# # Key-row load moved behind the parameter loads and digit preparation behind the degree count, with a small PSUM write added to each counting batch

A Trainium2 kernel in raw Bass, reviewed for correctness before it was run.

## The reference

~~~python
import numpy as np
import jax
import jax.numpy as jnp
def _softmax(x, axis=-1):
    return jax.nn.softmax(x, axis=axis)
def _gelu(x):
    return jax.nn.gelu(x, approximate=True)
def _silu(x):
    return jax.nn.silu(x)
def _sigmoid(x):
    return jax.nn.sigmoid(x)
def _layernorm(x, axis=-1, eps=1e-05):
    m = jnp.mean(x, axis=axis, keepdims=True)
    v = jnp.var(x, axis=axis, keepdims=True)
    return (x - m) / jnp.sqrt(v + eps)
def _scatter_add(tgt, idx, src, axis=0):
    return tgt.at[idx].add(src)
def _segment_sum(src, seg, n):
    return jax.ops.segment_sum(src, seg, n)
kernel_name = 'mk_gnn_preln_d2_gnn_r8_0a64fb'
def setup_inputs(seed: int=0):
    np.random.seed(seed)
    _w = jnp.asarray
    def _rec_inputs():
        import jax
        import jax.numpy as jnp
        _gk = jax.random.key(seed)
        x = -0.0005121 + 1.001 * jax.random.normal(jax.random.fold_in(_gk, 1), (12500, 32), jnp.float32)
        _s = jax.random.randint(jax.random.fold_in(_gk, 2), (100000,), 0, 12500, jnp.int32)
        _d = jax.random.randint(jax.random.fold_in(_gk, 3), (100000,), 0, 12500, jnp.int32)
        _loop = jnp.arange(12500, dtype=jnp.int32)
        src = jnp.concatenate([_s, _d, _loop])
        dst = jnp.concatenate([_d, _s, _loop])
        _o = jnp.argsort(dst, stable=True)
        src = src[_o]
        dst = dst[_o]
        edge_attr_32 = 0.000216709 + 1.00012 * jax.random.normal(jax.random.fold_in(_gk, 12), (212500, 32), jnp.float32)
        edge_attr_4 = 0.000714719 + 1.00021 * jax.random.normal(jax.random.fold_in(_gk, 13), (212500, 4), jnp.float32)
        return (x, src, dst, edge_attr_32, edge_attr_4)
    x, src, dst, edge_attr_32, edge_attr_4 = _rec_inputs()
    def _L0_gnn_setup():
        import jax, jax.numpy as jnp
        import numpy as np
        N_NODES = 12500
        key = jax.random.key(seed)
        k1, k2, k3, k4 = jax.random.split(key, 4)
        features = jax.random.normal(k1, (N_NODES, 32), dtype=jnp.float32)
        src = jax.random.randint(k2, (200000,), 0, N_NODES, dtype=jnp.int64)
        dst = jax.random.randint(k3, (200000,), 0, N_NODES, dtype=jnp.int64)
        weight = jax.random.normal(k4, (32, 32), dtype=jnp.float32) * (1.0 / np.sqrt(32.0))
        bias = jnp.zeros((32,), dtype=jnp.float32)
        return {'features': features, 'src': src, 'dst': dst, 'weight': weight, 'bias': bias}
    _L0_gnn_all = _L0_gnn_setup()
    _L0_gnn_in = {k: v for k, v in _L0_gnn_all.items() if k in ('weight', 'bias')}
    del _L0_gnn_all
    def _L1_gnn_setup():
        import jax, jax.numpy as jnp
        import numpy as np
        MUL = 8
        N_NODES = 12500
        N_EDGES = 100000
        EDGE_DIM = 32
        MLP_DIM = 64
        W_NUMEL = 4 * MUL * MUL
        ALPHA = 0.25
        C110 = 1.0 / np.sqrt(3.0)
        SI_SCALE = 1.0 / np.sqrt(MUL)
        key = jax.random.key(seed)
        ks = jax.random.split(key, 10)
        node_attr = jax.random.normal(ks[0], (N_NODES, 4 * MUL), dtype=jnp.float32)
        edge_index = jax.random.randint(ks[1], (2, N_EDGES), 0, N_NODES, dtype=jnp.int64)
        edge_sh = jax.random.normal(ks[2], (N_EDGES, 4), dtype=jnp.float32)
        edge_feat = jax.random.normal(ks[3], (N_EDGES, EDGE_DIM), dtype=jnp.float32)
        W1 = jax.random.normal(ks[4], (EDGE_DIM, MLP_DIM), dtype=jnp.float32) / np.sqrt(EDGE_DIM)
        b1 = jnp.zeros((MLP_DIM,), dtype=jnp.float32)
        W2 = jax.random.normal(ks[5], (MLP_DIM, W_NUMEL), dtype=jnp.float32) / np.sqrt(MLP_DIM)
        b2 = jnp.zeros((W_NUMEL,), dtype=jnp.float32)
        si_w0 = jax.random.normal(ks[6], (MUL, MUL), dtype=jnp.float32)
        si_w1 = jax.random.normal(ks[7], (MUL, MUL), dtype=jnp.float32)
        return {'node_attr': node_attr, 'edge_index': edge_index, 'edge_sh': edge_sh, 'edge_feat': edge_feat, 'W1': W1, 'b1': b1, 'W2': W2, 'b2': b2, 'si_w0': si_w0, 'si_w1': si_w1}
    _L1_gnn_all = _L1_gnn_setup()
    _L1_gnn_in = {k: v for k, v in _L1_gnn_all.items() if k in ('W1', 'b1', 'W2', 'b2', 'si_w0', 'si_w1')}
    del _L1_gnn_all
    return {'x': x, 'src': src, 'dst': dst, 'edge_attr_32': edge_attr_32, 'edge_attr_4': edge_attr_4, 'L0_gnn_weight': _L0_gnn_in['weight'], 'L0_gnn_bias': _L0_gnn_in['bias'], 'L1_gnn_W1': _L1_gnn_in['W1'], 'L1_gnn_b1': _L1_gnn_in['b1'], 'L1_gnn_W2': _L1_gnn_in['W2'], 'L1_gnn_b2': _L1_gnn_in['b2'], 'L1_gnn_si_w0': _L1_gnn_in['si_w0'], 'L1_gnn_si_w1': _L1_gnn_in['si_w1']}
def reference(x, src, dst, edge_attr_32, edge_attr_4, L0_gnn_weight, L0_gnn_bias, L1_gnn_W1, L1_gnn_b1, L1_gnn_W2, L1_gnn_b2, L1_gnn_si_w0, L1_gnn_si_w1):
    import jax
    import jax.numpy as jnp
    def _L0_gnn_ref(features, src, dst, weight, bias):
        import jax, jax.numpy as jnp
        import numpy as np
        N_NODES = 12500
        n = features.shape[0]
        ones = jnp.ones(src.shape[0], dtype=features.dtype)
        deg_out = jax.ops.segment_sum(ones, src, num_segments=n)
        deg_in = jax.ops.segment_sum(ones, dst, num_segments=n)
        norm_src = jax.lax.rsqrt(jnp.maximum(deg_out, 1.0))
        norm_dst = jax.lax.rsqrt(jnp.maximum(deg_in, 1.0))
        h = features * norm_src[:, None]
        msgs = h[src]
        agg = jax.ops.segment_sum(msgs, dst, num_segments=n)
        agg = agg * norm_dst[:, None]
        out = agg @ weight + bias
        return jax.nn.relu(out)
    def _L1_gnn_ref(node_attr, edge_index, edge_sh, edge_feat, W1, b1, W2, b2, si_w0, si_w1):
        import jax, jax.numpy as jnp
        import numpy as np
        MUL = 8
        N_NODES = 12500
        N_EDGES = 100000
        EDGE_DIM = 32
        MLP_DIM = 64
        W_NUMEL = 4 * MUL * MUL
        ALPHA = 0.25
        C110 = 1.0 / np.sqrt(3.0)
        SI_SCALE = 1.0 / np.sqrt(MUL)
        n = node_attr.shape[0]
        e = edge_sh.shape[0]
        h = jax.nn.relu(edge_feat @ W1 + b1)
        w = (h @ W2 + b2).reshape(e, 4, MUL, MUL)
        w_000, w_011, w_101, w_110 = (w[:, 0], w[:, 1], w[:, 2], w[:, 3])
        s = node_attr[:, :MUL]
        v = node_attr[:, MUL:].reshape(n, MUL, 3)
        src, dst = (edge_index[0], edge_index[1])
        s_e = s[src]
        v_e = v[src]
        sh0 = edge_sh[:, 0]
        sh1 = edge_sh[:, 1:4]
        m0 = ALPHA * (jnp.einsum('ei,eio->eo', s_e * sh0[:, None], w_000) + C110 * jnp.einsum('eim,em,eio->eo', v_e, sh1, w_110))
        m1 = ALPHA * (jnp.einsum('ei,em,eio->eom', s_e, sh1, w_011) + jnp.einsum('eim,eio->eom', v_e * sh0[:, None, None], w_101))
        out0 = jax.ops.segment_sum(m0, dst, num_segments=n)
        out1 = jax.ops.segment_sum(m1.reshape(e, MUL * 3), dst, num_segments=n).reshape(n, MUL, 3)
        out0 = out0 + SI_SCALE * (s @ si_w0)
        out1 = out1 + SI_SCALE * jnp.einsum('nim,io->nom', v, si_w1)
        return jnp.concatenate([out0, out1.reshape(n, MUL * 3)], axis=-1)
    edge_index = jnp.stack([src, dst])
    h = jnp.maximum(_layernorm(x, axis=-1), 0.0)
    x = x + _L0_gnn_ref(h, src, dst, L0_gnn_weight, L0_gnn_bias)
    h = jnp.maximum(_layernorm(x, axis=-1), 0.0)
    x = x + _L1_gnn_ref(h, edge_index, edge_attr_4, edge_attr_32, L1_gnn_W1, L1_gnn_b1, L1_gnn_W2, L1_gnn_b2, L1_gnn_si_w0, L1_gnn_si_w1)
    return x
_drawn_inputs = setup_inputs
def setup_inputs(seed=0):
    import zlib
    import numpy as np
    out = dict(_drawn_inputs(seed))
    spreads = {'L0_gnn_bias': (0.0, 0.1), 'L1_gnn_b1': (0.0, 0.1), 'L1_gnn_b2': (0.0, 0.1)}
    factors = {}
    for name, (base, spread) in spreads.items():
        noise = np.random.default_rng([zlib.crc32(name.encode()), seed]).standard_normal(out[name].shape)
        drawn = base * np.exp(spread * noise) if base else spread * noise
        out[name] = jnp.asarray(drawn.astype(out[name].dtype))
    for name, factor in factors.items():
        out[name] = (out[name] * factor).astype(out[name].dtype)
    return out
~~~

## The kernel before

This version passed the check below.

Parts that the change does not touch are left out, as marked.

~~~python
from contextlib import ExitStack
import numpy as np
import concourse.bass as bass
from concourse import mybir
ALU = mybir.AluOpType
ACT = mybir.ActivationFunctionType
F32 = mybir.dt.float32
BF16 = mybir.dt.bfloat16
I32 = mybir.dt.int32
AX = mybir.AxisListType.X
P = 128
N_NODES, N_EDGES = 12500, 212500
FEAT, HID, MUL = 32, 64, 8
BR = 4
BLOCK = P * BR
BLOCKS = -(-N_NODES // BLOCK)
NR = BLOCKS * BR
NODES = P * NR
BR_LOG, BLOCK_LOG = BR.bit_length() - 1, BLOCK.bit_length() - 1
TILES = 8
CHUNK = TILES * P
RING = 4
CHUNKS = -(-N_EDGES // (CHUNK * RING)) * RING
ITERS = CHUNKS // RING
WIN = 68
ACC_W = NODES + WIN
EARLY = 28
EARLY_ITERS = EARLY // RING
A_ITERS = EARLY // 2
A_UNITS = A_ITERS * (RING + 2)
REG_ITERS = ITERS - EARLY_ITERS
UNITS = ((0, 0), (0, 1), (1, 0), (0, 2), (0, 3), (1, 1))
LOOK = 1
N_PARAMS = 7 + RING
EPS = 1e-5
ALPHA, C110, SI_SCALE = 0.25, 1.0 / np.sqrt(3.0), 1.0 / np.sqrt(float(MUL))
HB = 16
QUAD = 4
QUADS = HB // QUAD
HBATCH = CHUNKS * TILES // HB
TABLE_PARTS = 5
PART_BLOCKS = BLOCKS // TABLE_PARTS
EARLY_LINKS = 5
CENTRED = 4
MID_LINKS = 16
SUMMED = 6 * MUL
MW = SUMMED + 3 * MUL
GROUP = 16
GROUP_LOG = GROUP.bit_length() - 1
GROUPS = -(-NODES // (P * GROUP))
MADE = TILES - 1
LAST_TILES = -(-(N_EDGES - (CHUNKS - 1) * CHUNK) // P)
PLAIN = 2
BESIDE_MADE = (0, 2)
M_BESIDE = 2 * (A_ITERS - PLAIN)
M_ALL = M_BESIDE + RING * (REG_ITERS - A_ITERS) - 1
def gnn_program(nc, x_rows, src_all, src_chunks, src_rows, dst_all, dst_chunks, edge_t, sh_chunks,
                w_l0, b_l0, w1, b1, w2, skip_w, sel, ident_in, out):
    assert EARLY % RING == 0 and REG_ITERS > A_ITERS + 1
    assert BLOCKS % TABLE_PARTS == 0
    assert TILES // 2 < LAST_TILES <= MADE
    assert CHUNKS % (2 * HB // TILES) == 0 and CHUNKS % 2 == 0
    with ExitStack() as ctx:
        def sb(name, shape, dt=F32):
            return ctx.enter_context(nc.sbuf_tensor(name, shape, dt))
        def sem(name):
            return ctx.enter_context(nc.semaphore(name))
        table1 = nc.dram_tensor("table1", [NODES, FEAT], F32).ap()
        table2 = nc.dram_tensor("table2", [NODES, FEAT], F32).ap()
        bounds = nc.dram_tensor("bounds", [2, CHUNKS], F32).ap()
        key_rows = nc.dram_tensor("key_rows", [CHUNKS, P], F32).ap()
        ps = ctx.enter_context(nc.psum_tensor("ps", [P, 8, 512], F32))
        W_BANK, R_BANK, H_BANK, S_BANK = 0, 2, 4, 6
        KEY_BANK = H_BANK + 1
# ... lines 75 to 111 left out
        T_ALL = CHUNKS * TILES
# ... lines 113 to 129 left out
        early_src = ef[:, :].bitcast(I32)
        early_digit = ps[:, W_BANK:W_BANK + 2, :].rearrange("p b e -> p (b e)").bitcast(I32)
        early_sel = flat_b[:, CHUNK:CHUNK + TILES * NR].rearrange("p (t r) -> p t r", r=NR)
        early_p = hid[:, :, :].rearrange("p b e -> p (b e)")
# ... lines 134 to 140 left out
        o += FEAT * GROUP
        iota_r_ps = ps[:, KEY_BANK, P:P + NR]
        keys = flat_a[:, o:o + RING * P].rearrange("p (j e) -> p j e", e=P)
        assert o + RING * P <= 2 * TILES * P
        assert (P + NR) * QUAD <= 2 * o
        PIECE = GROUPS * GROUP * FEAT // A_ITERS
# ... lines 147 to 155 left out
        flat_q = q[:, :, :, :, :, :].rearrange("p b h g t i -> p (b h g t i)")
        key_i = flat_q[0:CHUNKS // 2, 0:2 * P].bitcast(I32).rearrange("q (s e) -> q s e", s=2)
        key_f = flat_q[0:CHUNKS // 2, 2 * P:4 * P].rearrange("q (s e) -> q s e", s=2)
        early_g = flat_q[:, 0:TILES * (FEAT + 1)].rearrange("p (t f) -> p t f", f=FEAT + 1)
        later_w = 2 * CHUNKS
        later = early_r_all[0:1, 0:2 * later_w].rearrange("a (b c) -> a b c", b=2)
        early_norm = ps[:, KEY_BANK, 2 * P:2 * P + TILES]
        early_mean = ps[:, KEY_BANK, 2 * P + TILES:2 * P + 2 * TILES]
        early_x = flat_q[:, TILES * (FEAT + 3):TILES * (2 * FEAT + 3)].rearrange("p (t f) -> p t f", f=FEAT)
        src_loaded, dst_loaded, dstc_loaded, x_loaded, par_loaded = (
# ... lines 166 to 189 left out
        key_ready, source_ready, rows_psum, chosen_ready, row_made = (
            sem(n) for n in ("key_ready", "source_ready", "rows_psum", "chosen_ready", "row_made"))
        src_tiles_in, digits_made, key_rows_out = sem("src_tiles_in"), sem("digits_made"), sem("key_rows_out")
        whole_clear, whole_in, split_ready = sem("whole_clear"), sem("whole_in"), sem("split_ready")
        split_chain, split_step = sem("split_chain"), sem("split_step")
# ... lines 195 to 209 left out
        fin_ready, out_ready, out_stored = sem("fin_ready"), sem("out_ready"), sem("out_stored")
        def by_block(dram):
            return dram.rearrange("(b p r) f -> p b r f", p=P, r=BR)
        def blocks_of(tile):
            return tile[:, :, :].rearrange("p (b r) f -> p b r f", r=BR)
        def wait(eng, s, value):
            if not isinstance(value, int) or value > 0:
                eng.wait_ge(s, value)
        def over_iterations(eng, body):
            body(0)
            with eng.Fori(1, ITERS - 1) as i:
                body(i)
            body(ITERS - 1)
        def final_blocks(eng, c):
            return eng.value_load(row_i[0:1, 2, bass.ds(c, 1)], min_val=0, max_val=BLOCKS - 1)
        def next_block(eng, done, final, finish):
            with eng.If(final > eng.snap(done, min_val=0, max_val=BLOCKS)):
                finish(eng.snap(done, min_val=0, max_val=BLOCKS - 1))
                eng.reg_add(done, done, 1)
        def other_blocks(eng, done, finish):
            with eng.Fori(eng.snap(done, min_val=0, max_val=BLOCKS - 1), BLOCKS) as b:
                finish(nc.s_assert_within(b, min_val=0, max_val=BLOCKS - 1))
        def counter(eng, name):
            reg = eng.alloc_register(name)
            eng.reg_mov(reg, 0)
            return reg
        def ef_of(j):
            return ef[64 * (j % 2):64 * (j % 2) + 64, 512 * (j // 2):512 * (j // 2) + 512]
        def by_column(staged):
            return staged.rearrange("f (p r) -> f r p", r=BR)
        def block_rows(dram, b):
            return by_block(dram)[:, bass.ds(b, 1), :, :].rearrange("p b r f -> p (b r) f")
        def block_columns(tile, b):
            return tile[:, bass.ds(b * BR, BR), :]
        assert BLOCK <= CHUNK and BLOCK <= NR * FEAT
        staged1 = ef[0:FEAT + 1, 0:BLOCK]
        flat_hn = hn[:, :, :].rearrange("p r f -> p (r f)")
        staged2 = flat_hn[:, 0:BLOCK]
        mid_ps = ps[:, W_BANK, 0:BR * (FEAT + 1)].rearrange("p (r f) -> p r f", f=FEAT + 1)
        fin_ps = ps[:, S_BANK, 256:256 + BR * FEAT].rearrange("p (r f) -> p r f", f=FEAT)
        GATH = 16 * TILES
        def is_last(i, j, iterations):
            return isinstance(i, int) and i == iterations - 1 and j == RING - 1
        def landed1(i, stage, j):
            before = GATH * (EARLY_ITERS + PLAIN)
            per = 16 * MADE if j in BESIDE_MADE else GATH
            if stage == "plain":
                return GATH * i + GATH * (EARLY_ITERS + 1)
            if stage == "beside":
                return per * i + (before - per * (PLAIN - 1))
            skipped = 16 * (MADE - LAST_TILES) if is_last(i, j, REG_ITERS) else 0
            return 16 * MADE * i + (before + per * (A_ITERS - PLAIN) - 16 * MADE * (A_ITERS - 1) - skipped)
        def landed2(i, j):
            skipped = 16 * (TILES - LAST_TILES) if is_last(i, j, ITERS) else 0
            return GATH * i + (landed1(REG_ITERS - 1, "alone", j) + GATH - skipped)
        def half_tiles(c, h):
            return min(4, tiles_of(c) - 4 * h)
        def tiles_of(c):
            return LAST_TILES if isinstance(c, int) and c == CHUNKS - 1 else TILES
        def number(i, j):
            return RING * i + (j + M_BESIDE - RING * A_ITERS)
        def beside_number(i, j):
            return 2 * i + (j // 2 - 2 * PLAIN)
        def key_load(i, j):
            return i - (PLAIN if j in BESIDE_MADE else A_ITERS)
        w_ps = [ps[:, W_BANK + 2 * b:W_BANK + 2 * b + 2, :].rearrange("p b (u w) -> p (b u) w", w=256)
                for b in range(2)]
        block = ctx.enter_context(nc.Block())
        @block.sync
        def _(sp):
            for j in range(RING):
                sp.dma_start(idx[:, j, :], src_chunks[j]).then_inc(idx_in[j], 16)
                if j == 0:
                    sp.dma_start(blocks_of(x), by_block(x_rows)).then_inc(x_loaded, 16)
            sp.dma_start(src_i, src_all).then_inc(src_loaded, 16)
            sp.dma_start(key_i, src_rows[:, MADE * P:].rearrange("(q s) e -> q s e", s=2)).then_inc(src_tiles_in, 16)
            sp.dma_start(dst_c, dst_chunks.rearrange("(q s) e -> q s e", s=2)).then_inc(dstc_loaded, 16)
            sp.dma_start(dst_i, dst_all).then_inc(dst_loaded, 16)
            sp.dma_start(w_l0_s[:, :], w_l0).then_inc(par_loaded, 16)
            sp.dma_start(b_l0_s[:, :], b_l0.to_broadcast([P, FEAT])).then_inc(par_loaded, 16)
            for j in range(RING):
                sp.dma_start(w1_s[32 * j:32 * j + 32, :], w1).then_inc(par_loaded, 16)
            sp.dma_start(b1_s[:, :], b1).then_inc(par_loaded, 16)
            sp.wait_ge(params_clear, 1)
            sp.dma_start(w2_s[0:HID + 1, :], w2).then_inc(par_loaded, 16)
            sp.dma_start(sel_s[0:96, :], sel).then_inc(par_loaded, 16)
            sp.dma_start(sel_s[96:P, :], skip_w).then_inc(par_loaded, 16)
            sp.dma_start(ident[:, :], ident_in).then_inc(par_loaded, 16)
            def load0(i):
                for j in range(RING):
                    sp.wait_ge(gathered[j], GATH * (i + 1))
                    sp.dma_start(idx[:, j, :], load_from(src_chunks, RING * i + RING + j)).then_inc(idx_in[j], 16)
            def load_key(c, j):
                row = key_rows[c:c + 1, :] if isinstance(c, int) else key_rows[bass.ds(c, 1), :]
                sp.dma_start(keys[:, j, :], row.to_broadcast([P, P])).then_inc(keys_in[j], 16)
            def load1(i, stage):
                for j in range(RING):
                    sp.wait_ge(gathered[j], landed1(i, stage, j))
                    sp.dma_start(idx[:, j, :], load_from(src_chunks, RING * i + (EARLY + RING + j))).then_inc(idx_in[j], 16)
                    if stage == "alone" or stage == "beside" and j in BESIDE_MADE:
                        sp.wait_ge(key_ready, (number(i, j) if stage == "alone" else beside_number(i, j)) + 1)
                        load_key(RING * i + (EARLY + RING + j), j)
            def load_from(dram, c):
                return dram[c] if isinstance(c, int) else dram[bass.ds(c, 1)].rearrange("a p k -> (a p) k")
            with sp.Fori(0, EARLY_ITERS - 1) as i:
                load0(i)
            sp.dma_start(early_src, src_rows[0:1, :].to_broadcast([P, CHUNK])).then_inc(early_src_in, 16)
            load0(EARLY_ITERS - 1)
            sp.wait_ge(bounds_done, 2)
            for k in range(2):
                sp.dma_start(bounds[k:k + 1, :].rearrange("a (q s) -> (a q) s", s=2), mm_c[:, k, :]).then_inc(bounds_out, 16)
            sp.wait_ge(digits_made, 1)
            sp.dma_start(key_rows.rearrange("(q s) e -> q s e", s=2), key_f).then_inc(key_rows_out, 16)
            sp.wait_ge(bounds_out, 32)
            for k in range(2):
                sp.dma_start(bound[:, k, :], bounds[k:k + 1, :].to_broadcast([P, CHUNKS])).then_inc(bounds_in, 16)
            sp.wait_ge(whole_clear, 1)
            sp.wait_ge(table1_out, 16 * TABLE_PARTS)
            full = GROUPS - 1
            sp.dma_start(whole[:, 0:full, :], table1[0:full * P * GROUP, :].rearrange(
                "(k p b) f -> p k (b f)", p=P, b=GROUP)).then_inc(whole_in, 16)
            sp.dma_start(whole[0:(NODES - full * P * GROUP) // GROUP, full, :], table1[full * P * GROUP:, :].rearrange(
                "(p b) f -> p (b f)", b=GROUP)).then_inc(whole_in, 16)
            sp.wait_ge(key_rows_out, 16)
            for j in range(RING):
                load_key(EARLY + RING * (PLAIN if j in BESIDE_MADE else A_ITERS) + j, j)
            for i in range(PLAIN):
                load1(i, "plain")
            with sp.Fori(PLAIN, A_ITERS) as i:
                load1(i, "beside")
            with sp.Fori(A_ITERS, REG_ITERS - 1) as i:
                load1(i, "alone")
            for j in range(RING):
                sp.wait_ge(gathered[j], landed1(REG_ITERS - 1, "alone", j))
                sp.dma_start(idx[:, j, :], src_chunks[j]).then_inc(idx_in[j], 16)
                sp.dma_start(sh[:, j, :, :], sh_chunks[j].rearrange("p (t d) -> p t d", d=4)).then_inc(sh_in[j], 16)
            sp.wait_ge(mid_ready, BLOCKS)
            for j in range(RING):
                sp.dma_start(ef_of(j), edge_t[j]).then_inc(ef_in[j], 16)
            sp.wait_ge(rows_ready, 1)
            blocks2 = counter(sp, "sp_blocks2")
            def store(b):
                sp.wait_ge(out_ready, b + 1)
                sp.dma_start(block_rows(out, b), block_columns(xc, b)).then_inc(out_stored, 16)
            with sp.Fori(0, ITERS - 1) as i:
                final = final_blocks(sp, RING * i + (LOOK - 1))
                for j in range(RING):
                    c = RING * i + j
                    sp.wait_ge(hidden_psum, 2 * c + 2)
                    sp.dma_start(ef_of(j), load_from(edge_t, c + RING)).then_inc(ef_in[j], 16)
                    sp.wait_ge(gathered[j], landed2(i, j))
                    sp.dma_start(idx[:, j, :], load_from(src_chunks, c + RING)).then_inc(idx_in[j], 16)
                    sp.wait_ge(messages_ready, c + 1)
                    sp.dma_start(sh[:, j, :, :].rearrange("p t d -> p (t d)"),
                                 load_from(sh_chunks, c + RING)).then_inc(sh_in[j], 16)
                next_block(sp, blocks2, final, store)
            next_block(sp, blocks2, final_blocks(sp, RING * (ITERS - 1) + (LOOK - 1)), store)
            other_blocks(sp, blocks2, store)
            sp.wait_ge(out_stored, 16 * BLOCKS)
        @block.gpsimd
        def _(pool):
            pool.iota(iota_all[:, :], [[1, P]], base=0, channel_multiplier=0,
                      allow_small_or_imprecise_dtypes=True).then_inc(iota_done, 1)
            pool.iota(part[:, :], [[1, 1]], base=0, channel_multiplier=1,
# ... lines 374 to 400 left out
            with pool.Fori(PLAIN - 1, A_ITERS - 1) as i:
                gather(i, table1, i + (EARLY_ITERS + 1), beside(i), lambda j: MADE if j in BESIDE_MADE else TILES)
            gather(A_ITERS - 1, table1, A_ITERS + EARLY_ITERS, beside(A_ITERS - 1), lambda j: MADE)
            last = REG_ITERS - A_ITERS - 2
            with pool.Fori(0, last) as i:
                gather(i, table1, i + (EARLY_ITERS + 1 + A_ITERS), alone(i), lambda j: MADE)
            gather(last, table1, ITERS - 1, alone(last), lambda j: LAST_TILES if j == RING - 1 else MADE)
            pool.wait_ge(table2_out, 16 * BLOCKS)
            over_iterations(pool, lambda i: gather(
# ... lines 410 to 412 left out
        def _(act):
# ... lines 414 to 459 left out
            def next_sources(e):
                act.wait_ge(early_digits, e + 1)
                row = src_rows[e + 1:e + 2, :] if isinstance(e, int) else src_rows[bass.ds(e + 1, 1), :]
                act.dma_start(early_src, row.to_broadcast([P, CHUNK])).then_inc(early_src_in, 16)
            def distances(c, b):
# ... lines 465 to 548 left out
            for n in range(-(-NR // 4)):
                k = min(4, NR - 4 * n)
                act.wait_ge(turned, n + 1)
                dest = acc_a[96:P, bass.ds(4 * n // BR * BLOCK, BLOCK)].rearrange(
                    "f (p r) -> f r p", r=BR)[:, 4 * n % BR:4 * n % BR + k, :]
                act.activation(dest, ps[0:32, S_BANK + n % 2, 0:128 * k].rearrange("f (r p) -> f r p", p=P),
                               ACT.Copy).then_inc(turned_used, 1)
            def relu(i, j, h):
                if isinstance(i, int) and i >= ITERS:
                    return
                act.wait_ge(hidden_psum, 2 * (RING * i + j) + h + 1)
                act.activation(hid[0:HID, h, :], ps[0:HID, H_BANK + h, :], ACT.Relu,
                               bias=b1_s[:, 0:1]).then_inc(hidden_ready, 1)
            def coefs(i, j):
# ... lines 563 to 598 left out
        def _(pe):
            windows = [counter(pe, f"pe_windows{k}") for k in range(2)]
            deg = ps[:, H_BANK, 0:NR]
            pe.wait_ge(zero_ready, 1)
            pe.matmul(deg, zero_b, zero_b[:, 0:NR], start=True, stop=False, skip_group_check=True)
# ... lines 604 to 615 left out
            def segment_sums(oh, rows, b, done, tiles):
                for t in range(tiles):
                    r = rows(t)
                    mm = pe.matmul(ps[0:r.shape[1], S_BANK + b, 0:WIN], r, oh(t),
                                   start=(t == 0), stop=(t == tiles - 1))
                mm.then_inc(done, 1)
# ... lines 622 to 631 left out
            def early_norms(e):
                pe.wait_ge(early_p_ready, e + 1)
                for t in range(TILES):
                    mm = pe.matmul(ps[:, W_BANK + t // 4, NR * (t % 4):NR * (t % 4 + 1)],
                                   early_p[:, P * t:P * (t + 1)], norm_src[:, :], start=True, stop=True)
                mm.then_inc(early_norm_psum, 1)
            def source_rows(m, b, chosen_before):
# ... lines 639 to 642 left out
                for k in range(GROUPS):
                    for n in range(3):
                        mm = pe.matmul(ps[:, R_BANK + b, :], source[:, b, k, :], split[n][:, k, :],
                                       start=(k == 0 and n == 0), stop=(k == GROUPS - 1 and n == 2))
                mm.then_inc(rows_psum, 1)
# ... lines 648 to 698 left out
            for n in range(-(-NR // 4)):
                wait(pe, turned_used, n - 1)
                for r in range(4 * n, min(NR, 4 * n + 4)):
                    k = (r - 4 * n) * P
                    mm = pe.transpose(ps[0:32, S_BANK + n % 2, k:k + P], hn[:, r, :], ident[:, :])
                mm.then_inc(turned, 1)
            def half(i, j, ahead):
# ... lines 706 to 709 left out
            def hidden(i, j):
# ... lines 711 to 715 left out
                for at in (0, 256):
                    for h in range(2):
                        row = 64 * (j % 2) + 32 * h
                        mm = pe.matmul(ps[0:HID, H_BANK + h, at:at + 256], w1_s[row:row + 32, :],
                                       ef[row:row + 32, 512 * (j // 2) + at:512 * (j // 2) + at + 256], start=True,
                                       stop=True, tile_position=(row, 0))
# ... lines 722 to 729 left out
                    mm = pe.matmul(w_ps[h][:, t, :], hid[:, h, P * t:P * t + P], w2_s[:, :], start=True, stop=True)
                mm.then_inc(weights_ready, 1)
            def messages_of(b):
                return lambda t: msgs[:, b, t, :]
            def layer2(i):
                for j in range(RING):
                    c = RING * i + j
                    b = j % 2
                    weights(*half(i, j, 2))
                    weights(*half(i, j, 3))
                    hidden(i + (j + 2) // RING, (j + 2) % RING)
                    pe.wait_ge(onehot2_ready, c + 1)
                    pe.wait_ge(messages_ready, c + 1)
                    wait(pe, added2, c - 1)
                    window_sums(c, messages_of(b), b, seg2_done, 1)
                    if j == LOOK:
                        next_block(pe, blocks2, final_blocks(pe, RING * i + (LOOK - 1)), out_block)
            hidden(0, 0)
            pe.wait_ge(weights_scaled, 1)
            weights(0, 0, 0)
            weights(0, 0, 1)
            hidden(0, 1)
            pe.wait_ge(turned_used, -(-NR // 4))
            blocks2 = counter(pe, "pe_blocks2")
            def out_block(b):
                pe.wait_ge(fin_go, b + 1)
                for r in range(BR):
                    mm = pe.matmul(fin_ps[:, r, :], by_column(staged2)[:, r, :], sel_s[:, :],
                                   start=True, stop=True)
                mm.then_inc(fin_ready, 1)
            over_iterations(pe, layer2)
            other_blocks(pe, blocks2, out_block)
        @block.vector
        def _(dve):
            extra = dve.alloc_register("dve_extra")
            sums = [counter(dve, f"dve_sums{k}") for k in range(2)]
            dve.sem_inc(opened[0], 1)
            dve.sem_inc(opened[1], 1)
            copied = dve.alloc_register("dve_copied")
            dve.reg_mov(extra, 0)
            dve.reg_mov(copied, 0)
            chain = [0]
            def link(ins):
                chain[0] += 1
                ins.then_inc(dve_chain, 1)
                dve.wait_ge(dve_chain, chain[0])
            def rows(ap, n):
                return ap[:, :, None].to_broadcast([P, NR, n])
            def inverse_root(y, number, times_v, link):
                n = y.shape[1]
                dve.sem_inc(root_asked, 1)
                dve.wait_ge(root_given, number)
                t = stat[:, 0, 0:n]
                link(dve.reciprocal(y, root[:, 0:n]))
                link(dve.scalar_tensor_tensor(out=t, in0=y, scalar=-0.5, in1=y, op0=ALU.mult, op1=ALU.mult))
                link(times_v(t))
                link(dve.scalar_tensor_tensor(out=y, in0=t, scalar=1.5, in1=y, op0=ALU.add, op1=ALU.mult))
            dve.memset(zero[:, :], 0.0).then_inc(zero_made, 1)
            dve.memset(one[:, :], 1.0).then_inc(zero_made, 1)
            dve.memset(w2_s[:, :], 0.0).then_inc(params_clear, 1)
            dve.memset(zero_b, 0.0).then_inc(zero_ready, 1)
            link(dve.memset(g[:, :, :, FEAT:FEAT + 1], 1.0))
            link(dve.memset(eps[:, :], EPS))
            dve.wait_ge(iota_done, 2)
            for iota, m in ((iota_p, P), (iota_r, NR)):
                link(dve.tensor_copy(iota, iota_all[:, 0:m, None].to_broadcast([P, m, QUAD])))
            dve.wait_ge(src_loaded, 16)
            link(dve.tensor_scalar(src_p, src_i, BR_LOG, P - 1, ALU.logical_shift_right, ALU.bitwise_and))
            link(dve.tensor_scalar(src_b, src_i, BLOCK_LOG, BR_LOG, ALU.logical_shift_right,
                                   ALU.logical_shift_left))
            link(dve.scalar_tensor_tensor(out=src_r, in0=src_i, scalar=BR - 1, in1=src_b,
                                          op0=ALU.bitwise_and, op1=ALU.bitwise_or))
            link(dve.tensor_scalar(low_i, src_i.rearrange("p (c t) -> p c t", t=TILES)[:, :, MADE],
                                   GROUP - 1, None, ALU.bitwise_and))
            link(dve.tensor_copy(low[:, :], low_i))
            dve.wait_ge(src_tiles_in, 16)
            link(dve.tensor_scalar(key_i, key_i, GROUP_LOG, None, ALU.logical_shift_right))
            dve.tensor_copy(key_f, key_i).then_inc(digits_made, 1)
            for k in range(GROUPS):
                link(dve.tensor_scalar(first[:, k:k + 1], part[:, :], float(P * k), None, ALU.add))
            link(dve.tensor_copy(dig_p, src_p))
            link(dve.tensor_copy(dig_r, src_r))
            def count(i):
                for b in range(2):
                    n = 2 * i + b
                    wait(dve, hist_used, n - 1)
                    for iota, dig, oh, m in ((iota_p, dig_p, oh_p, P), (iota_r, dig_r, oh_r, NR)):
                        for k in range(QUADS):
                            ins = dve.tensor_tensor(
                                oh[:, b, k, :, :], iota,
                                dig[:, None, bass.ds(n * HB + k * QUAD, QUAD)].to_broadcast([P, m, QUAD]),
                                ALU.is_equal)
                    ins.then_inc(hist_ready, 1)
            count(0)
            with dve.Fori(1, HBATCH // 2) as i:
                count(i)
            dve.wait_ge(degrees_done, 1)
            dve.wait_ge(variances_made, 1)
            link(dve.scalar_tensor_tensor(out=stat[:, 1, :], in0=ps[:, H_BANK, 0:NR], scalar=1.0, in1=stat[:, 3, :],
                                          op0=ALU.max, op1=ALU.mult))
            inverse_root(norm_src[:, :], 1, lambda t: dve.tensor_tensor(t, t, stat[:, 1, :], ALU.mult), link)
            for k in range(TABLE_PARTS):
                part_r = slice(k * PART_BLOCKS * BR, (k + 1) * PART_BLOCKS * BR)
                dve.scalar_tensor_tensor(
                    out=hn[:, part_r, :], in0=xc[:, part_r, :], scalar=0.0,
                    in1=norm_src[:, part_r, None].to_broadcast([P, PART_BLOCKS * BR, FEAT]),
                    op0=ALU.max, op1=ALU.mult).then_inc(table1_ready, 1)
            dve.memset(whole[:, GROUPS - 1, :], 0.0).then_inc(whole_clear, 1)
            dve.wait_ge(dstc_loaded, 16)
            dve.tensor_reduce(mm_c[:, 0, :], dst_c, AX, ALU.min).then_inc(bounds_done, 1)
            dve.tensor_reduce(mm_c[:, 1, :], dst_c, AX, ALU.max).then_inc(bounds_done, 1)
            dve.wait_ge(dst_loaded, 16)
            link(dve.tensor_copy(dst_rel[:, :], dst_i))
            dve.memset(acc_a[:, :], 0.0).then_inc(acc_a_clear, 1)
            dve.wait_ge(key_rows_out, 16)
            link(dve.memset(early_g[:, :, FEAT:FEAT + 1], 1.0))
            dve.wait_ge(bounds_in, 32)
            link(dve.tensor_tensor(dst_rel[:, :].rearrange("p (c t) -> p c t", t=TILES),
                                   dst_rel[:, :].rearrange("p (c t) -> p c t", t=TILES),
                                   bound[:, 0, :, None].to_broadcast([P, CHUNKS, TILES]), ALU.subtract))
            link(dve.tensor_copy(row_i[:, 0, :], bound[0:1, 0, :]))
            link(dve.tensor_tensor(row_i[:, 1, :], bound[0:1, 1, :], bound[0:1, 0, :], ALU.subtract))
            link(dve.memset(later, float(NODES - 1)))
            link(dve.tensor_copy(later[:, 0, 0:CHUNKS - 1], bound[0:1, 0, 1:CHUNKS]))
            shift, k = 1, 0
            while shift < CHUNKS:
                link(dve.tensor_tensor(later[:, 1 - k, 0:CHUNKS], later[:, k, 0:CHUNKS],
                                       later[:, k, shift:shift + CHUNKS], ALU.min))
                shift, k = 2 * shift, 1 - k
            link(dve.tensor_copy(row_i[:, 2, :], later[:, k, 0:CHUNKS]))
            link(dve.tensor_scalar(row_i[:, 2, :], row_i[:, 2, :], BLOCK_LOG, None, ALU.logical_shift_right))
            dve.sem_inc(rows_ready, 1)
            def make_onehot(c, b, done):
                dve.tensor_tensor(onehot[:, b, :, :], iota_all[:, None, 0:WIN].to_broadcast([P, TILES, WIN]),
                                  dst_rel[:, bass.ds(c * TILES, TILES)][:, :, None].to_broadcast([P, TILES, WIN]),
                                  ALU.is_equal).then_inc(done, 1)
            def add_sums(at, b, layer, done):
                m = (FEAT + 1, MW)[layer]
                here = acc_a[0:m, bass.ds(at, WIN)]
                dve.tensor_tensor(here, here, ps[0:m, S_BANK + b, 0:WIN], ALU.add).then_inc(done, 1)
            def bounds_of(c):
                return (dve.value_load(row_i[0:1, 0, bass.ds(c, 1)], min_val=0, max_val=NODES - 1),
                        dve.value_load(row_i[0:1, 1, bass.ds(c, 1)], min_val=0, max_val=NODES))
            def wait_sums(layer):
                dve.reg_add(sums[layer], sums[layer], 1)
                dve.wait_ge((seg1_done, seg2_done)[layer], dve.snap(sums[layer]))
            def more_windows(c, b, base, span, layer):
                with dve.If(span > WIN - 1):
                    dve.reg_add(copied, copied, 1)
                    dve.tensor_copy(dst_x[:, :], dst_rel[:, bass.ds(c * TILES, TILES)]).then_inc(x_copied, 1)
                    with dve.Fori(WIN, span + 1, WIN) as off:
                        dve.wait_ge(x_copied, dve.snap(copied))
                        dve.reg_add(extra, extra, 1)
                        n = dve.snap(extra)
                        dve.tensor_scalar(dst_x[:, :], dst_x[:, :], -float(WIN), None, ALU.add).then_inc(x_shifted, 1)
                        dve.wait_ge(x_shifted, n)
                        dve.tensor_tensor(onehot[:, b, :, :], iota_all[:, None, 0:WIN].to_broadcast([P, TILES, WIN]),
                                          dst_x[:, :, None].to_broadcast([P, TILES, WIN]),
                                          ALU.is_equal).then_inc(opened[layer], 1)
                        wait_sums(layer)
                        at = nc.s_assert_within(base + off, min_val=0, max_val=NODES - 1)
                        add_sums(at, b, layer, x_added)
                        dve.wait_ge(x_added, n)
            def choose(m, c, j, b):
                if isinstance(m, int) and m >= M_ALL:
                    return
                dve.wait_ge(rows_psum, m + 1)
                wait(dve, row_made, m)
                dve.scalar_tensor_tensor(
                    out=chosen.rearrange("p f b -> p b f"),
                    in0=iota_all[:, 0:GROUP, None].to_broadcast([P, GROUP, FEAT]), scalar=low[:, bass.ds(c, 1)],
                    in1=ps[:, R_BANK + b, :].rearrange("p (b f) -> p b f", f=FEAT),
                    op0=ALU.is_equal, op1=ALU.mult).then_inc(chosen_ready, 1)
                dve.wait_ge(chosen_ready, m + 1)
                dve.tensor_reduce(g[:, j, MADE, 0:FEAT], chosen, AX, ALU.add).then_inc(row_made, 1)
            def next_rows(i, j):
                m = number(i, j)
                i1, j1 = i + (j + 1) // RING, (j + 1) % RING
                choose(m + 1, RING * i1 + (EARLY + j1), j1, (j + 1) % 2)
            def early_onehots(e):
                dve.wait_ge(early_src_in, 16 * (e + 1))
                dve.tensor_scalar(early_digit, early_src, BR_LOG, P - 1, ALU.logical_shift_right,
                                  ALU.bitwise_and).then_inc(early_digits, 1)
                dve.wait_ge(early_digits, e + 1)
# ... lines 914 to 926 left out
            def early_rows(e):
                dve.wait_ge(early_norm_psum, e + 1)
                dve.wait_ge(early_r_ready, e + 1)
                for b in range(2):
                    half = slice(4 * b, 4 * b + 4)
                    ins = dve.tensor_tensor(early_sel[:, half, :], early_r[:, half, :],
                                            ps[:, W_BANK + b, 0:4 * NR].rearrange("p (t r) -> p t r", r=NR), ALU.mult)
                ins.then_inc(early_chain, 1)
                dve.wait_ge(early_chain, EARLY_LINKS * e + 4)
# ... lines 936 to 1147 left out
def kernel(x, src, dst, edge_attr_32, edge_attr_4, L0_gnn_weight, L0_gnn_bias, L1_gnn_W1, L1_gnn_b1,
# ... lines 1149 to 1167 left out
    arrays = {
        "x_rows": xn,
        "src_all": s.reshape(CHUNKS * TILES, P).T,
        "src_chunks": s.reshape(CHUNKS, TILES, P).transpose(0, 2, 1),
        "src_rows": s.reshape(CHUNKS, CHUNK),
        "dst_all": d.reshape(CHUNKS * TILES, P).T,
        "dst_chunks": d.reshape(CHUNKS, CHUNK),
# ... lines 1175 to 1187 left out
    aps = {k: nc.dram_tensor(k, v.shape, mybir.dt.from_np(v.dtype), kind="ExternalInput").ap()
           for k, v in arrays.items()}
    out = nc.dram_tensor("out", (NODES, FEAT), F32, kind="ExternalOutput").ap()
# ... lines 1191 to 1194 left out
~~~

## The change

The change takes work off the start of the kernel. The load of `key_i` goes behind the parameter loads on the sync queue, and the shift and copy that produce `key_f` move from before the degree histogram to after `table1` is made, where they are first needed. Each histogram batch also gets a one-column VectorE memset in a spare column of `KEY_BANK`. It touches no SBUF, so it leaves a gap between bursts of two-input VectorE work in which GpSimd can use the shared SBUF port.

~~~diff
--- before.py
+++ after.py
@@ -281,9 +281,8 @@
                 sp.dma_start(idx[:, j, :], src_chunks[j]).then_inc(idx_in[j], 16)
                 if j == 0:
                     sp.dma_start(blocks_of(x), by_block(x_rows)).then_inc(x_loaded, 16)
             sp.dma_start(src_i, src_all).then_inc(src_loaded, 16)
-            sp.dma_start(key_i, src_rows[:, MADE * P:].rearrange("(q s) e -> q s e", s=2)).then_inc(src_tiles_in, 16)
             sp.dma_start(dst_c, dst_chunks.rearrange("(q s) e -> q s e", s=2)).then_inc(dstc_loaded, 16)
             sp.dma_start(dst_i, dst_all).then_inc(dst_loaded, 16)
             sp.dma_start(w_l0_s[:, :], w_l0).then_inc(par_loaded, 16)
             sp.dma_start(b_l0_s[:, :], b_l0.to_broadcast([P, FEAT])).then_inc(par_loaded, 16)
@@ -294,8 +293,9 @@
             sp.dma_start(w2_s[0:HID + 1, :], w2).then_inc(par_loaded, 16)
             sp.dma_start(sel_s[0:96, :], sel).then_inc(par_loaded, 16)
             sp.dma_start(sel_s[96:P, :], skip_w).then_inc(par_loaded, 16)
             sp.dma_start(ident[:, :], ident_in).then_inc(par_loaded, 16)
+            sp.dma_start(key_i, src_rows[:, MADE * P:].rearrange("(q s) e -> q s e", s=2)).then_inc(src_tiles_in, 16)
             def load0(i):
                 for j in range(RING):
                     sp.wait_ge(gathered[j], GATH * (i + 1))
                     sp.dma_start(idx[:, j, :], load_from(src_chunks, RING * i + RING + j)).then_inc(idx_in[j], 16)
@@ -801,11 +801,8 @@
                                           op0=ALU.bitwise_and, op1=ALU.bitwise_or))
             link(dve.tensor_scalar(low_i, src_i.rearrange("p (c t) -> p c t", t=TILES)[:, :, MADE],
                                    GROUP - 1, None, ALU.bitwise_and))
             link(dve.tensor_copy(low[:, :], low_i))
-            dve.wait_ge(src_tiles_in, 16)
-            link(dve.tensor_scalar(key_i, key_i, GROUP_LOG, None, ALU.logical_shift_right))
-            dve.tensor_copy(key_f, key_i).then_inc(digits_made, 1)
             for k in range(GROUPS):
                 link(dve.tensor_scalar(first[:, k:k + 1], part[:, :], float(P * k), None, ALU.add))
             link(dve.tensor_copy(dig_p, src_p))
             link(dve.tensor_copy(dig_r, src_r))
@@ -819,8 +816,9 @@
                                 oh[:, b, k, :, :], iota,
                                 dig[:, None, bass.ds(n * HB + k * QUAD, QUAD)].to_broadcast([P, m, QUAD]),
                                 ALU.is_equal)
                     ins.then_inc(hist_ready, 1)
+                    dve.memset(ps[:, KEY_BANK, NR + P:NR + P + 1], 0.0)
             count(0)
             with dve.Fori(1, HBATCH // 2) as i:
                 count(i)
             dve.wait_ge(degrees_done, 1)
@@ -834,8 +832,11 @@
                     out=hn[:, part_r, :], in0=xc[:, part_r, :], scalar=0.0,
                     in1=norm_src[:, part_r, None].to_broadcast([P, PART_BLOCKS * BR, FEAT]),
                     op0=ALU.max, op1=ALU.mult).then_inc(table1_ready, 1)
             dve.memset(whole[:, GROUPS - 1, :], 0.0).then_inc(whole_clear, 1)
+            dve.wait_ge(src_tiles_in, 16)
+            link(dve.tensor_scalar(key_i, key_i, GROUP_LOG, None, ALU.logical_shift_right))
+            dve.tensor_copy(key_f, key_i).then_inc(digits_made, 1)
             dve.wait_ge(dstc_loaded, 16)
             dve.tensor_reduce(mm_c[:, 0, :], dst_c, AX, ALU.min).then_inc(bounds_done, 1)
             dve.tensor_reduce(mm_c[:, 1, :], dst_c, AX, ALU.max).then_inc(bounds_done, 1)
             dve.wait_ge(dst_loaded, 16)
~~~

## The check

The check is the build for the chip, then a run in the instruction-level simulator with its race detector on. The run must end, and the outputs must be finite and agree with the reference within bounds. The ways it can end:

A. it passes
B. a data race: two accesses to the same memory (SBUF, PSUM or DRAM) that nothing orders, a PSUM bank conflict among them
C. a semaphore race: a wait that different increments can meet, or an increment or clear that is not ordered with a wait and can change what the wait sees
D. deadlock or hang: instructions wait on each other for ever, whether the build finds the cycle, the simulator stops, or the run times out
E. NaN or inf turns up in an output or on the way
F. wrong values: finite, but they differ from the reference by more than the check allows
G. a read of memory that was never written or still holds another tile's data, or an access out of bounds
H. the build refuses the kernel: no space, an operand or instruction that the hardware rules do not allow, or a check of the builder such as low-precision accumulation
I. the chip stops the program with an error

## The review, before the run

**Moved load and digits: cycles.** SP now issues `key_i` after `sp.wait_ge(params_clear, 1)`, which one of VectorE's first memsets satisfies. That is before any `load0` wait, so `src_tiles_in` reaches 16 whatever the later phases do. VectorE makes the digits after `whole_clear` and before `bounds_done`. SP waits `bounds_done` 2, then `digits_made` 1, and dumps `key_f`. VectorE waits `key_rows_out` only later. No cycle is visible. A hidden wait on `digits_made` ahead of `variances_made` would make one, but the shown consumer is SP alone.

**Moved code: aliasing.** `key_i` is `flat_q[0:104, 0:256]` and `key_f` is columns 256:512. `early_g` is 0:264 and `early_x` is 280:536.
- Columns 0:256 are now occupied during the count, where they used to be free by then.
- The `flat_q` views listed beside them are early-phase views. The ones-column write in `early_g` follows `dve.wait_ge(key_rows_out, 16)`.
- `dig_p` and `dig_r` could not lie over `key_f` in the old version either.

Found safe.

**Chain counts.** `link` numbers itself in program order, so moving one link renumbers consistently. `digits_made` is still incremented once. `src_tiles_in` still gets 16.

**Values.** `key_f` is the same shifted integer as before. SP reads it only after `digits_made`. Safe.

**The added memset: address.** BLOCKS is 25, so NR is 100, and the target is `ps[:, 5, 228:229]`. `iota_r_ps` ends at 228 and `early_norm` starts at 256, so the column is free and in bounds. The write is fp32, so PSUM's 4-byte write rule holds. The degree matmuls use bank 4, so PE does not share the bank during the count. Layer 2 overwrites the column much later. Values are not at risk.

**The added memset: order.** This deserves the least trust. `dve.memset(ps[:, KEY_BANK, NR + P:NR + P + 1], 0.0)` runs once per batch, 104 times, always on the same bytes. It carries no `then_inc`, and it comes after the instruction that increments `hist_ready`.
- In `count(0)`, batch 0 has `wait(dve, hist_used, -1)` and batch 1 has `wait(dve, hist_used, 0)`. Both emit nothing, so no wait at all stands between memsets 0 and 1.
- In steady state, batch n+1 waits `hist_used >= n`. That proves PE consumed batch n-1, whose `hist_ready` was raised before memset n was issued.
- Memset n is covered only when batch n+1's `hist_ready` has gone through PE and come back, which orders it before memset n+3. Memsets n+1 and n+2 are unordered with it.

So there is a write-after-write on one VectorE queue with only program order behind it. The Trainium skill's VectorE page says the drain after each op is not a data-visibility fence, although its measured cases are reads after writes.

The existing code appears to treat program order as insufficient. `choose` has `wait(dve, row_made, m)`, whose only visible purpose is to hold the next write of `chosen` behind the previous read on the same engine. `link(dve.memset(later, ...))` separates that memset from an overlapping `tensor_copy`. No VectorE pair in the shown code overwrites the same bytes without a semaphore. On silicon an in-order engine writing equal zeros is harmless, but a detector that wants completion before the next overlapping access will report it.

**Second exposure.** `iota_r_ps` lies in the same bank, and the lines that fill and read it are not shown. If ScalarE fills it at start-up, nothing shown orders that against the memsets. The Trainium skill's PSUM page makes a shared bank and quadrant a collision even at disjoint columns. The relevant ScalarE lines are not shown.

**What would make it pass.** The detector would have to accept same-engine overwrites in program order, and ScalarE would have to stay out of bank 5 during the count.

Chances: A 0.33, B 0.58, C 0.01, D 0.03, E 0.01, F 0.01, G 0.01, H 0.01, I 0.01.

Forecast: B.

## The result

The version failed with a data race.

~~~text
RaceCondition: Single-core race (core 0)
WRITE(ps) without proper synchronization with prior op WRITE(ps) which is DVE instruction #31, but this WRITE is only synchronized with DVE instructions through #22.
Prior Instruction I-6677 : DVE Memset out=[dt.float32@ps_set+2788:[[4096, 128], [1, 1]]] mode=Const constant=0 
Current Instruction I-6686 : DVE Memset out=[dt.float32@ps_set+2788:[[4096, 128], [1, 1]]] mode=Const constant=0 
~~~

## The repair

A later version passed the same check. Against the failing version:

~~~diff
--- before.py
+++ after.py
@@ -800,30 +800,32 @@
             link(dve.scalar_tensor_tensor(out=src_r, in0=src_i, scalar=BR - 1, in1=src_b,
                                           op0=ALU.bitwise_and, op1=ALU.bitwise_or))
             link(dve.tensor_scalar(low_i, src_i.rearrange("p (c t) -> p c t", t=TILES)[:, :, MADE],
                                    GROUP - 1, None, ALU.bitwise_and))
             link(dve.tensor_copy(low[:, :], low_i))
             for k in range(GROUPS):
                 link(dve.tensor_scalar(first[:, k:k + 1], part[:, :], float(P * k), None, ALU.add))
             link(dve.tensor_copy(dig_p, src_p))
             link(dve.tensor_copy(dig_r, src_r))
+            port_free = sem("port_free")
             def count(i):
                 for b in range(2):
                     n = 2 * i + b
                     wait(dve, hist_used, n - 1)
                     for iota, dig, oh, m in ((iota_p, dig_p, oh_p, P), (iota_r, dig_r, oh_r, NR)):
                         for k in range(QUADS):
                             ins = dve.tensor_tensor(
                                 oh[:, b, k, :, :], iota,
                                 dig[:, None, bass.ds(n * HB + k * QUAD, QUAD)].to_broadcast([P, m, QUAD]),
                                 ALU.is_equal)
                     ins.then_inc(hist_ready, 1)
-                    dve.memset(ps[:, KEY_BANK, NR + P:NR + P + 1], 0.0)
+                    wait(dve, port_free, n)
+                    dve.memset(ps[:, KEY_BANK, NR + P:NR + P + 1], 0.0).then_inc(port_free, 1)
             count(0)
             with dve.Fori(1, HBATCH // 2) as i:
                 count(i)
             dve.wait_ge(degrees_done, 1)
             dve.wait_ge(variances_made, 1)
             link(dve.scalar_tensor_tensor(out=stat[:, 1, :], in0=ps[:, H_BANK, 0:NR], scalar=1.0, in1=stat[:, 3, :],
                                           op0=ALU.max, op1=ALU.mult))
             inverse_root(norm_src[:, :], 1, lambda t: dve.tensor_tensor(t, t, stat[:, 1, :], ALU.mult), link)
             for k in range(TABLE_PARTS):
~~~

## Which parts matter

Each of these was run through the same check:

- only the part of the repair at lines 809 to 809 (from `def count(i):`) of the failing version: failed with a data race, as before

## Why

**The cause.** `dve.memset(ps[:, KEY_BANK, NR + P:NR + P + 1], 0.0)` runs once per histogram batch, always on the same bytes, and carries no `then_inc`. With NR = 100, P = 128 and KEY_BANK = 5, its first element is 5·512 + 228 = 2788. That is the `ps_set+2788` of both instructions in the message.

**Which two memsets.** VectorE's data instructions can be counted from the start of its block.

| Numbers | Instructions |
|---|---|
| 1–4 | memsets of `zero`, `one`, `w2_s`, `zero_b` |
| 5–6 | ones column of `g`, `eps` |
| 7–8 | `iota_p`, `iota_r` copies |
| 9–13 | `src_p`, `src_b`, `src_r`, `low_i`, `low` |
| 14–20 | the `first` loop, GROUPS = 7 trips |
| 21–22 | `dig_p`, `dig_r` |
| 23–30 | batch 0: two one-hots × QUADS = 4 `tensor_tensor` |
| 31 | batch 0's memset |

Instruction #31 is therefore the memset of batch 0, and #22 is the linked copy into `dig_r`. The current instruction is nine names later (I-6686 against I-6677). That spacing is eight `tensor_tensor` plus one memset, so it is batch 1's memset.

**Why nothing orders them.** The last wait VectorE made on its own work is the `dve_chain` wait inside `link(dve.tensor_copy(dig_r, src_r))`, which covers #22. Batch 0 calls `wait(dve, hist_used, n - 1)` with −1 and batch 1 with 0, and the helper `wait` emits nothing for a constant that is not positive. Batch 1's memset thus starts with proof only through #22, while the earlier write to the same word is #31. The detector does not take VectorE's program order as an ordering, so it reports a write after a write.

**Later batches.** The PE handshake would not have covered them either. Batch n+1 waits for `hist_used` n, which shows that batch n−1 was consumed. The `hist_ready` increment of batch n sits on a `tensor_tensor` in front of memset n, so it says nothing of that memset. The run stopped at the first pair, so this part rests on the code, and the PE lines that raise `hist_used` are left out.

**The repair.** Two lines remove the fault: `.then_inc(port_free, 1)` on the memset, and `wait(dve, port_free, n)` in front of it. Before memset n the semaphore has been offered exactly n increments, one per earlier memset. A wait for n can be met only when all of them have completed. Batch 0's wait is for 0 and emits nothing, which is right because there is no earlier memset. This is a real ordering of the two writes and does not merely hide them from the detector.

The line `port_free = sem("port_free")` only declares the semaphore. Run alone, it failed with the same kind of race, as expected. The wait without the increment, and the increment without the wait, were not run. By the code the first would stop at n = 1 and the second would order nothing.

**What has nothing to do with it.** The later `key_i` load and the moved `key_f` digits stay in the passing version unchanged. So does the choice of bank 5 and column 228. The check therefore found no fault in the lifetimes of `key_i` and `key_f`, and no conflict with other engines in that bank.

**Not settled.** The runs do not show whether the gap that the memset opens for GpSimd gains any time. They also do not show whether a different spare column per batch would pass without a semaphore (not run).

## On a chip

Most likely only the checker objects: both writes put the same zero in the same word, and the shown code names no reader of that column before layer 2, where PE first writes partitions 0:64 of the bank and ScalarE reads only those. This rests on the code, part of which is left out. The Trainium skill's VectorE page does say the drain between two VectorE operations is not a data-visibility fence, but its measured cases are reads after writes, and it measures no overwrite of one instruction's output by a later one on the same engine.

## The review in hindsight

The forecast was right. The deciding step was to evaluate the wait on the first trips: "batch 0 has `wait(dve, hist_used, -1)` and batch 1 has `wait(dve, hist_used, 0)`. Both emit nothing, so no wait at all stands between memsets 0 and 1." That is exactly the reported pair. The remark that the memset comes after the instruction that raises `hist_ready` correctly rules out that batch's own `hist_ready` increment as cover.

The chance of 0.33 for a pass came from doubt whether the detector accepts program order on one engine. The review had evidence against that in `choose` and in the linked memset of `later`, and could have leaned on it harder.

One step was closed too easily. The review noted that columns 0:256 of `flat_q` are now occupied during the count, yet its argument about `dig_p` and `dig_r` covers only `key_f`, columns 256:512. In the old version `key_i` was dead once `key_f` had been made, so that argument says nothing of the lower half. "Found safe" was right, but it is the passing repair that shows it. The same run closes the second exposure, ScalarE in bank 5.

## What to carry to other kernels

When a VectorE instruction is added for its timing alone, its output still counts as a write: if it repeats on a fixed address, this race detector wants each repeat to be ordered after the completion of the one before, on the same engine too. Evaluate every existing wait at the first trips, because a wait for zero or less, emitted or skipped by a helper, leaves those trips unguarded. A semaphore raised by an instruction in front of the new one does not cover the new one, and declaring a semaphore with neither an increment nor a wait on it orders nothing.
